# Root product of the graph-aggregation blocks moved from split F32R operands to a single fp32 matmul, with its buffers, semaphores and weight waits

A Trainium2 kernel in raw Bass, reviewed for correctness before it was run.

## The reference

~~~python
import numpy as np
import jax
import jax.numpy as jnp
def _softmax(x, axis=-1):
    return jax.nn.softmax(x, axis=axis)
def _gelu(x):
    return jax.nn.gelu(x, approximate=True)
def _silu(x):
    return jax.nn.silu(x)
def _sigmoid(x):
    return jax.nn.sigmoid(x)
def _layernorm(x, axis=-1, eps=1e-05):
    m = jnp.mean(x, axis=axis, keepdims=True)
    v = jnp.var(x, axis=axis, keepdims=True)
    return (x - m) / jnp.sqrt(v + eps)
def _scatter_add(tgt, idx, src, axis=0):
    return tgt.at[idx].add(src)
def _segment_sum(src, seg, n):
    return jax.ops.segment_sum(src, seg, n)
kernel_name = 'mk_gnn_resnorm_d4_gnn_r16_afad52'
def setup_inputs(seed: int=0):
    np.random.seed(seed)
    _w = jnp.asarray
    def _rec_inputs():
        import jax
        import jax.numpy as jnp
        _gk = jax.random.key(seed)
        x = -0.0002928 + 1 * jax.random.normal(jax.random.fold_in(_gk, 1), (3125, 256), jnp.float32)
        _s = jax.random.randint(jax.random.fold_in(_gk, 2), (25000,), 0, 3125, jnp.int32)
        _d = jax.random.randint(jax.random.fold_in(_gk, 3), (25000,), 0, 3125, jnp.int32)
        _loop = jnp.arange(3125, dtype=jnp.int32)
        src = jnp.concatenate([_s, _d, _loop])
        dst = jnp.concatenate([_d, _s, _loop])
        _o = jnp.argsort(dst, stable=True)
        src = src[_o]
        dst = dst[_o]
        edge_attr_128 = -1.52775e-05 + 0.999936 * jax.random.normal(jax.random.fold_in(_gk, 12), (53125, 128), jnp.float32)
        return (x, src, dst, edge_attr_128)
    x, src, dst, edge_attr_128 = _rec_inputs()
    def _L0_gnn_setup():
        import jax, jax.numpy as jnp
        import numpy as np
        N_NODES = 1024
        N_EDGES = 16384
        D_NODE = 256
        D_EDGE = 128
        OUT_DIM = 256
        N_LAYERS = 3
        def _auto_mlp_dims(inp_dim, out_dim, n_layers):
            dims = np.logspace(np.log(inp_dim), np.log(out_dim), n_layers + 1, base=np.e)
            return [int(d) for d in np.round(dims)[1:]]
        def _segment_mean(data, seg, num_segments):
            s = jax.ops.segment_sum(data, seg, num_segments=num_segments, indices_are_sorted=True)
            c = jax.ops.segment_sum(jnp.ones((data.shape[0], 1), data.dtype), seg, num_segments=num_segments, indices_are_sorted=True)
            return s / jnp.maximum(c, 1.0)
        key = jax.random.key(seed)
        ks = jax.random.split(key, 12)
        n_embed = jax.random.normal(ks[0], (N_NODES, D_NODE), dtype=jnp.float32)
        e_embed = jax.random.normal(ks[1], (N_EDGES, D_EDGE), dtype=jnp.float32)
        senders = jnp.sort(jax.random.randint(ks[2], (N_EDGES,), 0, N_NODES))
        receivers = jax.random.randint(ks[3], (N_EDGES,), 0, N_NODES)
        dims = _auto_mlp_dims(2 * D_NODE, OUT_DIM, N_LAYERS)
        in_dims = [2 * D_NODE] + dims[:-1]
        params = {}
        for i, (di, do) in enumerate(zip(in_dims, dims)):
            params[f'W{i}'] = jax.random.normal(ks[4 + i], (di, do), dtype=jnp.float32) / np.sqrt(di)
            params[f'b{i}'] = jnp.zeros((do,), dtype=jnp.float32)
        params['Wg'] = jax.random.normal(ks[10], (D_EDGE, dims[-1]), dtype=jnp.float32) / np.sqrt(D_EDGE)
        return dict(n_embed=n_embed, e_embed=e_embed, senders=senders, receivers=receivers, **params)
    _L0_gnn_all = _L0_gnn_setup()
    _L0_gnn_in = {k: v for k, v in _L0_gnn_all.items() if k in ('W0', 'b0', 'W1', 'b1', 'W2', 'b2', 'Wg')}
    del _L0_gnn_all
    def _L1_gnn_setup():
        import jax, jax.numpy as jnp
        import numpy as np
        N_NODES = 3125
        N_EDGES = 50000
        D = 256
        def gcn_conv(x, edge_index, W, b, n_nodes):
            loops = jnp.arange(n_nodes, dtype=edge_index.dtype)
            src = jnp.concatenate([edge_index[0], loops])
            dst = jnp.concatenate([edge_index[1], loops])
            deg = jax.ops.segment_sum(jnp.ones_like(dst, dtype=x.dtype), dst, num_segments=n_nodes)
            dinv = jnp.where(deg > 0, jax.lax.rsqrt(deg), 0.0)
            norm = dinv[src] * dinv[dst]
            h = x @ W
            msg = h[src] * norm[:, None]
            out = jax.ops.segment_sum(msg, dst, num_segments=n_nodes)
            return out + b
        key = jax.random.key(seed)
        k1, k2, k3, k4 = jax.random.split(key, 4)
        x = jax.random.normal(k1, (N_NODES, D), dtype=jnp.float32)
        edge_index = jax.random.randint(k2, (2, N_EDGES), 0, N_NODES, dtype=jnp.int64)
        s = 1.0 / np.sqrt(D)
        W1 = jax.random.normal(k3, (D, D), dtype=jnp.float32) * s
        W2 = jax.random.normal(k4, (D, D), dtype=jnp.float32) * s
        b1 = jnp.zeros((D,), dtype=jnp.float32)
        b2 = jnp.zeros((D,), dtype=jnp.float32)
        return {'x': x, 'edge_index': edge_index, 'W1': W1, 'b1': b1, 'W2': W2, 'b2': b2}
    _L1_gnn_all = _L1_gnn_setup()
    _L1_gnn_in = {k: v for k, v in _L1_gnn_all.items() if k in ('W1', 'b1', 'W2', 'b2')}
    del _L1_gnn_all
    def _L2_gnn_setup():
        import jax, jax.numpy as jnp
        import numpy as np
        N_NODES = 3125
        N_EDGES = 50000
        D_IN = 256
        D_HID = 256
        D_OUT = 256
        def _sage_conv(x, src, dst, Wl, bl, Wr, num_nodes):
            msg = x[src]
            agg = jax.ops.segment_sum(msg, dst, num_segments=num_nodes)
            deg = jax.ops.segment_sum(jnp.ones((src.shape[0],), x.dtype), dst, num_segments=num_nodes)
            mean = agg / jnp.maximum(deg, 1.0)[:, None]
            return jnp.einsum('nd,od->no', mean, Wl) + bl + jnp.einsum('nd,od->no', x, Wr)
        key = jax.random.key(seed)
        ks = jax.random.split(key, 12)
        x = jax.random.normal(ks[0], (N_NODES, D_IN), dtype=jnp.float32)
        edge_index = jax.random.randint(ks[1], (2, N_EDGES), 0, N_NODES, dtype=jnp.int32)
        def lin(k, dout, din):
            return jax.random.normal(k, (dout, din), dtype=jnp.float32) * (1.0 / np.sqrt(din))
        return {'x': x, 'edge_index': edge_index, 'W1l': lin(ks[2], D_HID, D_IN), 'b1l': jnp.zeros((D_HID,), jnp.float32), 'W1r': lin(ks[3], D_HID, D_IN), 'W2l': lin(ks[4], D_HID, D_HID), 'b2l': jnp.zeros((D_HID,), jnp.float32), 'W2r': lin(ks[5], D_HID, D_HID), 'W3l': lin(ks[6], D_OUT, D_HID), 'b3l': jnp.zeros((D_OUT,), jnp.float32), 'W3r': lin(ks[7], D_OUT, D_HID)}
    _L2_gnn_all = _L2_gnn_setup()
    _L2_gnn_in = {k: v for k, v in _L2_gnn_all.items() if k in ('W1l', 'b1l', 'W1r', 'W2l', 'b2l', 'W2r', 'W3l', 'b3l', 'W3r')}
    del _L2_gnn_all
    def _L3_gnn_setup():
        import jax, jax.numpy as jnp
        import numpy as np
        N_NODES = 6250
        IN_FEATS = 256
        OUT_FEATS = 256
        N_EDGES = 200000
        key = jax.random.key(seed)
        k1, k2, k3, k4 = jax.random.split(key, 4)
        x = jax.random.normal(k1, (N_NODES, IN_FEATS), dtype=jnp.float32)
        edge_index = jax.random.randint(k2, (2, N_EDGES), 0, N_NODES, dtype=jnp.int64)
        scale = 1.0 / np.sqrt(IN_FEATS)
        W = jax.random.uniform(k3, (IN_FEATS, OUT_FEATS), dtype=jnp.float32, minval=-scale, maxval=scale)
        b = jax.random.uniform(k4, (OUT_FEATS,), dtype=jnp.float32, minval=-scale, maxval=scale)
        return {'x': x, 'edge_index': edge_index, 'W': W, 'b': b}
    _L3_gnn_all = _L3_gnn_setup()
    _L3_gnn_in = {k: v for k, v in _L3_gnn_all.items() if k in ('W', 'b')}
    del _L3_gnn_all
    return {'x': x, 'src': src, 'dst': dst, 'edge_attr_128': edge_attr_128, 'L0_gnn_W0': _L0_gnn_in['W0'], 'L0_gnn_b0': _L0_gnn_in['b0'], 'L0_gnn_W1': _L0_gnn_in['W1'], 'L0_gnn_b1': _L0_gnn_in['b1'], 'L0_gnn_W2': _L0_gnn_in['W2'], 'L0_gnn_b2': _L0_gnn_in['b2'], 'L0_gnn_Wg': _L0_gnn_in['Wg'], 'L1_gnn_W1': _L1_gnn_in['W1'], 'L1_gnn_b1': _L1_gnn_in['b1'], 'L1_gnn_W2': _L1_gnn_in['W2'], 'L1_gnn_b2': _L1_gnn_in['b2'], 'L2_gnn_W1l': _L2_gnn_in['W1l'], 'L2_gnn_b1l': _L2_gnn_in['b1l'], 'L2_gnn_W1r': _L2_gnn_in['W1r'], 'L2_gnn_W2l': _L2_gnn_in['W2l'], 'L2_gnn_b2l': _L2_gnn_in['b2l'], 'L2_gnn_W2r': _L2_gnn_in['W2r'], 'L2_gnn_W3l': _L2_gnn_in['W3l'], 'L2_gnn_b3l': _L2_gnn_in['b3l'], 'L2_gnn_W3r': _L2_gnn_in['W3r'], 'L3_gnn_W': _L3_gnn_in['W'], 'L3_gnn_b': _L3_gnn_in['b']}
def reference(x, src, dst, edge_attr_128, L0_gnn_W0, L0_gnn_b0, L0_gnn_W1, L0_gnn_b1, L0_gnn_W2, L0_gnn_b2, L0_gnn_Wg, L1_gnn_W1, L1_gnn_b1, L1_gnn_W2, L1_gnn_b2, L2_gnn_W1l, L2_gnn_b1l, L2_gnn_W1r, L2_gnn_W2l, L2_gnn_b2l, L2_gnn_W2r, L2_gnn_W3l, L2_gnn_b3l, L2_gnn_W3r, L3_gnn_W, L3_gnn_b):
    import jax
    import jax.numpy as jnp
    def _L0_gnn_ref(n_embed, e_embed, senders, receivers, W0, b0, W1, b1, W2, b2, Wg):
        import jax, jax.numpy as jnp
        import numpy as np
        N_NODES = 1024
        N_EDGES = 16384
        D_NODE = 256
        D_EDGE = 128
        OUT_DIM = 256
        N_LAYERS = 3
        def _auto_mlp_dims(inp_dim, out_dim, n_layers):
            dims = np.logspace(np.log(inp_dim), np.log(out_dim), n_layers + 1, base=np.e)
            return [int(d) for d in np.round(dims)[1:]]
        def _segment_mean(data, seg, num_segments):
            s = jax.ops.segment_sum(data, seg, num_segments=num_segments, indices_are_sorted=True)
            c = jax.ops.segment_sum(jnp.ones((data.shape[0], 1), data.dtype), seg, num_segments=num_segments, indices_are_sorted=True)
            return s / jnp.maximum(c, 1.0)
        h = jnp.concatenate([n_embed[senders], n_embed[receivers]], axis=-1)
        h = jnp.tanh(h @ W0 + b0)
        h = jnp.tanh(h @ W1 + b1)
        h = h @ W2 + b2
        h = h * (e_embed @ Wg)
        return _segment_mean(h, senders, n_embed.shape[0])
    def _L1_gnn_ref(x, edge_index, W1, b1, W2, b2):
        import jax, jax.numpy as jnp
        import numpy as np
        N_NODES = 3125
        N_EDGES = 50000
        D = 256
        def gcn_conv(x, edge_index, W, b, n_nodes):
            loops = jnp.arange(n_nodes, dtype=edge_index.dtype)
            src = jnp.concatenate([edge_index[0], loops])
            dst = jnp.concatenate([edge_index[1], loops])
            deg = jax.ops.segment_sum(jnp.ones_like(dst, dtype=x.dtype), dst, num_segments=n_nodes)
            dinv = jnp.where(deg > 0, jax.lax.rsqrt(deg), 0.0)
            norm = dinv[src] * dinv[dst]
            h = x @ W
            msg = h[src] * norm[:, None]
            out = jax.ops.segment_sum(msg, dst, num_segments=n_nodes)
            return out + b
        n = x.shape[0]
        out = gcn_conv(x, edge_index, W1, b1, n)
        out = jax.nn.relu(out)
        out = out + gcn_conv(x, edge_index, W2, b2, n)
        return out
    def _L2_gnn_ref(x, edge_index, W1l, b1l, W1r, W2l, b2l, W2r, W3l, b3l, W3r):
        import jax, jax.numpy as jnp
        import numpy as np
        N_NODES = 3125
        N_EDGES = 50000
        D_IN = 256
        D_HID = 256
        D_OUT = 256
        def _sage_conv(x, src, dst, Wl, bl, Wr, num_nodes):
            msg = x[src]
            agg = jax.ops.segment_sum(msg, dst, num_segments=num_nodes)
            deg = jax.ops.segment_sum(jnp.ones((src.shape[0],), x.dtype), dst, num_segments=num_nodes)
            mean = agg / jnp.maximum(deg, 1.0)[:, None]
            return jnp.einsum('nd,od->no', mean, Wl) + bl + jnp.einsum('nd,od->no', x, Wr)
        src, dst = (edge_index[0], edge_index[1])
        n = x.shape[0]
        h = _sage_conv(x, src, dst, W1l, b1l, W1r, n)
        h = jax.nn.relu(h)
        h = _sage_conv(h, src, dst, W2l, b2l, W2r, n)
        h = jax.nn.relu(h)
        h = _sage_conv(h, src, dst, W3l, b3l, W3r, n)
        return h
    def _L3_gnn_ref(x, edge_index, W, b):
        import jax, jax.numpy as jnp
        import numpy as np
        N_NODES = 6250
        IN_FEATS = 256
        OUT_FEATS = 256
        N_EDGES = 200000
        n = x.shape[0]
        row = edge_index[0]
        col = edge_index[1]
        h = x @ W + b
        agg = jax.ops.segment_sum(h[col], row, num_segments=n)
        deg = jax.ops.segment_sum(jnp.ones((edge_index.shape[1],), dtype=h.dtype), row, num_segments=n)
        inv_deg = jnp.where(deg > 0, 1.0 / jnp.where(deg > 0, deg, 1.0), 0.0)
        return agg * inv_deg[:, None]
    edge_index = jnp.stack([src, dst])
    x = _layernorm(x + _L0_gnn_ref(x, edge_attr_128, src, dst, L0_gnn_W0, L0_gnn_b0, L0_gnn_W1, L0_gnn_b1, L0_gnn_W2, L0_gnn_b2, L0_gnn_Wg), axis=-1)
    x = _layernorm(x + _L1_gnn_ref(x, edge_index, L1_gnn_W1, L1_gnn_b1, L1_gnn_W2, L1_gnn_b2), axis=-1)
    x = _layernorm(x + _L2_gnn_ref(x, edge_index, L2_gnn_W1l, L2_gnn_b1l, L2_gnn_W1r, L2_gnn_W2l, L2_gnn_b2l, L2_gnn_W2r, L2_gnn_W3l, L2_gnn_b3l, L2_gnn_W3r), axis=-1)
    x = _layernorm(x + _L3_gnn_ref(x, edge_index, L3_gnn_W, L3_gnn_b), axis=-1)
    return x
_drawn_inputs = setup_inputs
def setup_inputs(seed=0):
    import zlib
    import numpy as np
    out = dict(_drawn_inputs(seed))
    spreads = {'L0_gnn_b0': (0.0, 0.692),
     'L0_gnn_b1': (0.0, 0.443),
     'L0_gnn_b2': (0.0, 0.356),
     'L1_gnn_b1': (0.0, 0.1),
     'L1_gnn_b2': (0.0, 0.1),
     'L2_gnn_b1l': (0.0, 0.1),
     'L2_gnn_b2l': (0.0, 0.1),
     'L2_gnn_b3l': (0.0, 0.1)}
    factors = {}
    for name, (base, spread) in spreads.items():
        noise = np.random.default_rng([zlib.crc32(name.encode()), seed]).standard_normal(out[name].shape)
        drawn = base * np.exp(spread * noise) if base else spread * noise
        out[name] = jnp.asarray(drawn.astype(out[name].dtype))
    for name, factor in factors.items():
        out[name] = (out[name] * factor).astype(out[name].dtype)
    return out
~~~

## The kernel before

This version passed the check below.

Parts that the change does not touch are left out, as marked.

~~~python
from contextlib import ExitStack
import concourse.bass as bass
from concourse import mybir
F32 = mybir.dt.float32
F32R = mybir.dt.float32r
BF16 = mybir.dt.bfloat16
I32 = mybir.dt.int32
ALU = mybir.AluOpType
ACT = mybir.ActivationFunctionType
P = 128
NODES = 3125
T = 25
NP = P * T
D = 256
KD = D // P
C = 128
GC = 4
G = 104
EP = G * GC * C
H1 = 416
H1F = H1 // P
H1R = H1 - H1F * P
H1T, H1Q = H1F + 1, 3 * H1R
LOW = slice(2 * H1R, H1Q)
H2, H2T, H2P = 324, 3, 108
SW = D + 1
MW = D + 2
B = 5
TB = T // B
BW = TB * P
NW = BW // 2
HB = 2 * B
EXACT = 2048
OB = 16
ON = G * GC // OB
CELLS = NP * NP
EPS = 1e-5
ZERO_AT = (0, 2, 4)
ZW = 13 * SW
def wait(eng, sem, value):
    if not (isinstance(value, int) and value <= 0):
        eng.wait_ge(sem, value)
class Chain:
    def __init__(self, eng, sem):
        self.eng, self.sem, self.base, self.n = eng, sem, 0, 0
    def start(self, base):
# ... lines 47 to 50 left out
    def note(self, ins):
        self.n += 1
        ins.then_inc(self.sem, 1)
    def settle(self):
        wait(self.eng, self.sem, self.base + self.n)
def stand_alone(eng, s_up):
    eng.sem_inc(s_up)
# ... lines 58 to 68 left out
def build(nc, xT, x, src_col, dst_col, edge_T, W0, b0, W1, b1, W2b, Wg, gW, gb1, gb2, Wl, bl, Wr, W3, b3, out):
    ctx = ExitStack()
    with ctx:
        def sb(name, shape, dt=F32, c=ctx):
            return c.enter_context(nc.sbuf_tensor(name, shape, dt))
        def sem(name, c=ctx):
            return c.enter_context(nc.semaphore(name))
        def dram(name, shape):
            return nc.dram_tensor(name, shape, F32)
# ... lines 78 to 81 left out
        counts_v = counts[0:CELLS, :].rearrange("(b p a c) o -> b p a (c o)", b=HB, p=P, a=T)
        x_v = x.rearrange("(p a) c -> p a c", p=P)
        out_v = out.rearrange("(p a) c -> p a c", a=T)
        psum = [ctx.enter_context(nc.psum_tensor(f"bank{i}", [P, 512], F32)) for i in range(8)]
        s_up = sem("s_up")
        ident = sb("ident", [P, P])
        degree = sb("degree", [P, T])
        ones_row = sb("ones_row", [P, T])
        cnt_src = sb("cnt_src", [P, T])
        inv_src = sb("inv_src", [P, T])
        inv_dst = sb("inv_dst", [P, T])
        dinv = sb("dinv", [P, T])
        def split_product(pe, out, lhs, rhs, first, last):
            (lh, ll), (rh, rl) = lhs, rhs
            pe.matmul(out, lh.bitcast(F32R), rh.bitcast(F32R), start=first, stop=False)
            pe.matmul(out, lh.bitcast(F32R), rl.bitcast(F32R), start=False, stop=False)
            return pe.matmul(out, ll.bitcast(F32R), rh.bitcast(F32R), start=False, stop=last)
        with ExitStack() as ec:
            def esb(name, shape, dt=F32):
                return sb(name, shape, dt, ec)
            def esem(name):
                return sem(name, ec)
            lower = esb("lower", [P, P])
            src_i = esb("src_i", [P, G * GC], I32)
            dst_i = esb("dst_i", [P, G * GC], I32)
            cells = esb("cells", [P, G * GC, 2])
            digits = esb("digits", [P, G * GC, 2])
            iota_p = esb("iota_p", [P, P])
            trash = esb("trash", [P, 2])
# ... lines 111 to 123 left out
            with ExitStack() as sc:
# ... lines 125 to 153 left out
                def _(sp):
# ... lines 155 to 158 left out
                    def load(n, j):
                        sp.dma_start(xt[:, j], xT_v[:, :, bass.ds(n * P, P)]).then_inc(s_xt[j], 16)
                    def body(b):
                        for j in range(TB):
# ... lines 163 to 177 left out
                def _(pe):
                    pe.wait_ge(s_w, 32)
                    def degrees(n, slot):
                        pe.wait_ge(s_oh, n + 1)
                        for c in range(OB):
                            mm = pe.matmul(psum[6][:, 0:T], oh_p[:, slot, c], oh_t[:, slot, c],
                                           start=(isinstance(n, int) and n == 0 and c == 0),
                                           stop=(isinstance(n, int) and n == ON - 1 and c == OB - 1),
                                           skip_group_check=True)
                        mm.then_inc(s_deg, 1)
                    def body(b):
                        for j in range(TB):
# ... lines 190 to 417 left out
                    body(None, g)
                pool.wait_ge(s_sums, 16 * G * GC)
                pool.wait_ge(s_cnt, 16 * G * GC)
            @blk.tensor
            def _(pe):
                def transposes(g, c):
                    n = g * GC + c
                    pe.wait_ge(s_add, n + 1)
                    wait(pe, s_th1, n - 1)
                    for k in range(H1T):
                        mm = pe.transpose(bT[c % 2][:, k * C:(k + 1) * C], pre1[:, c, k * P:(k + 1) * P], ident[:])
                    mm.then_inc(s_T, 1)
                def first(g, m):
                    wait(pe, s_th2, H2T * g + m - 1 if m == 2 else H2T * g)
                    cols = slice(m * H2P, (m + 1) * H2P)
                    for k in range(H1F):
                        split_product(pe, bH[m % 2][0:H2P, :], (w1h[:, k, cols], w1l[:, k, cols]),
                                          (hidden1h[:, k], hidden1l[:, k]), k == 0, False)
                    pe.matmul(bH[m % 2][0:H2P, :], w1h[0:H1Q, H1F, cols].bitcast(F32R),
                              hidden1h[0:H1Q, H1F].bitcast(F32R), start=False, stop=True).then_inc(s_L1, 1)
                def second(g, c):
                    if c >= 2:
                        pe.wait_ge(s_gt, (g - 1) * GC + c - 1)
                    e = slice(c * C, (c + 1) * C)
                    for k in range(H2T):
                        split_product(pe, bO[c % 2][:, 0:D], (hidden2h[:, k, e], hidden2l[:, k, e]),
                                      (w2h[:, k], w2l[:, k]), k == 0, k == H2T - 1)
                    pe.matmul(bO[c % 2][:, D:2 * D], eT[:, e], wg[:], start=True, stop=True).then_inc(s_L2, 1)
                def body(g, front, back):
                    if front:
                        transposes(g, 0)
                        transposes(g, 1)
                    if back:
                        pe.wait_ge(s_ks, g)
                        wait(pe, s_sev, (g - 1) * GC)
                        for c in range(GC):
                            for s in range(2):
                                at = (c % 2) * 2 * C + s * C
                                mm = pe.transpose(bM[c // 2][:, at:at + C],
                                                  keys[:, c, s:s + 1].broadcast_to([P, P]), ident[:])
                            mm.then_inc(s_MR, 1)
                    if front:
                        transposes(g, 2)
# ... lines 461 to 489 left out
            def _(act):
                act.wait_ge(s_one, 4)
                def body(g, front, back):
                    def gated_out(c):
                        n = (g - 1) * GC + c
                        act.wait_ge(s_L2, n + 1)
                        wait(act, s_msg, n - GC + 1)
                        act.copy(gated[:, c], bO[c % 2][:, :]).then_inc(s_gt, 1)
                    if front:
                        wait(act, s_L1, H2T * g)
                        wait(act, s_lo1, GC * g)
                        for c in range(GC):
# ... lines 502 to 507 left out
                            act.activation(hidden1[:, :, e], src, ACT.Tanh)
                            act.activation(hidden1h[:, :, e].bitcast(F32R), src, ACT.Tanh).then_inc(s_th1, 1)
                    if back:
                        for c in range(1 if front else 0, GC):
# ... lines 512 to 514 left out
                        for c in range(GC):
                            act.wait_ge(s_msg, (g - 1) * GC + c + 1)
                            act.copy(msgh[:, c, 0:D].bitcast(F32R), msg[:, c]).then_inc(s_him, 1)
                    def second_tanh(m):
                        rows = H2P - 1 if m == H2T - 1 else H2P
# ... lines 520 to 528 left out
                    if back:
                        for c in range(GC):
                            n = (g - 1) * GC + c
                            act.wait_ge(s_S, n + 1)
                            wait(act, s_sums, 16 * (n - GC + 1))
                            act.copy(msum[:, c], bS[c][:, 0:SW]).then_inc(s_sev, 1)
                    if front:
                        second_tanh(H2T - 1)
                edge_loop(act, body)
            @blk.vector
            def _(v):
# ... lines 540 to 576 left out
                def body(g, front, back, more=2):
# ... lines 578 to 585 left out
                    for c in range(GC):
                        if back:
                            compare(g, c)
                        if front:
# ... lines 590 to 597 left out
                            v.tensor_tensor(hidden1h[LOW, H1F, e].bitcast(F32R), hidden1[LOW, H1F, e],
                                            hidden1h[LOW, H1F, e], ALU.subtract).then_inc(s_lo1, 1)
                    if back:
                        ch.start((g - 1) * per_group)
# ... lines 602 to 608 left out
                        for c in range(GC):
                            n = (g - 1) * GC + c
                            v.wait_ge(s_him, n + 1)
                            v.tensor_tensor(msgl[:, c, 0:D].bitcast(F32R), msg[:, c], msgh[:, c, 0:D],
                                            ALU.subtract).then_inc(s_lom, 1)
                        v.wait_ge(s_M, g * GC)
                        ch.link(v.tensor_scalar(later[:], before[:], 0.5, None, ALU.is_ge))
# ... lines 616 to 619 left out
                    if front:
                        for m in range(H2T):
# ... lines 622 to 629 left out
                            v.tensor_tensor(hidden2l[0:rows_m, m].bitcast(F32R), hidden2[0:rows_m, m],
                                            hidden2h[0:rows_m, m], ALU.subtract).then_inc(s_lo2, 1)
                    else:
                        cells_out()
                v.memset(msgh[:], 1.0).then_inc(s_one, 1)
                v.memset(msgl[:], 0.0).then_inc(s_one, 1)
                v.memset(hidden2h[:], 1.0).then_inc(s_one, 1)
                v.memset(hidden2l[:], 0.0).then_inc(s_one, 1)
                sender_rows(0)
                receiver_rows(0)
                adds(0, range(GC))
                v.wait_ge(s_one, 4)
                body(0, True, False)
                body(1, True, True)
                with v.Fori(2, G - 2) as g:
                    body(g, True, True)
                body(G - 2, True, True, 1)
                body(G - 1, True, True, 0)
                body(G, False, True, 0)
        parts = [sb(f"parts{i}", [P, 2, T, D]) for i in range(2)]
        high, low = [p[:, 0] for p in parts], [p[:, 1] for p in parts]
        own = sb("own", [P, T, D])
        R = sb("R", [P, T, D])
        hst = sb("hst", [P, TB, D])
        stats = sb("stats", [P, TB, 6])
        mv = sb("mv", [P, TB, 2])
        rstd = sb("rstd", [P, TB])
        w_l = sb("w_l", [P, KD, 2 * D])
        bias_r = sb("bias_r", [P, D])
        many = sb("many", [1, 1], I32)
        def flat(X, t):
            return X[:, bass.ds(t, 1), :].rearrange("p a c -> p (a c)")
        with ExitStack() as lc:
            tab = (parts[1][:].rearrange("p z a c -> p (z a c)")[:, 0:T * SW]
                   .rearrange("p (a w) -> p a w", w=SW))
            xs = sb("xs", [P, TB, D], c=lc)
            hT = sb("hT", [P, 2, KD, P], c=lc)
            tmp = sb("tmp", [P, TB, D], c=lc)
            bias_l = sb("bias_l", [P, 2, D], c=lc)
            most = sb("most", [P, 4], c=lc)
            names1 = "wt v v2 sq h x cp tr xt rm r mx mt".split()
            tmp2 = sb("own_part", [P, TB, D], c=lc)
            N1 = {n: sem("n_" + n, lc) for n in names1}
            n_t = [sem(f"n_t{j}", lc) for j in range(2)]
            bU, bMost, bV = psum[0:TB], psum[5], psum[6:8]
            block = lc.enter_context(nc.Block())
            def norm_loop(eng, body):
                body(0)
                with eng.Fori(1, B) as b:
# ... lines 679 to 686 left out
            def _(act):
                act.dma_start(w_l[:], gW.rearrange("(k p) n -> p k n", p=P)).then_inc(N1["wt"], 16)
                for q, row in enumerate((gb1, gb2)):
                    act.dma_start(bias_l[:, q], row.broadcast_to([P, D])).then_inc(N1["wt"], 16)
                act.wait_ge(N1["sq"], 1)
                act.activation(dinv[:], dinv[:], ACT.Sqrt).then_inc(N1["sq"], 1)
                def body(b):
                    act.wait_ge(N1["sq"], 2 * b + 3)
                    act.activation(rstd[:], rstd[:], ACT.Sqrt).then_inc(N1["sq"], 1)
                    for i in range(TB + 1):
                        n = b * TB + i
                        if i < TB:
                            act.wait_ge(N1["h"], n + 1)
                            wait(act, N1["r"], n - TB + 1)
                            d = dinv[:, bass.ds(n, 1)]
                            act.activation(xs[:, i], hst[:, i], ACT.Copy, scale=d).then_inc(N1["x"], 1)
                            act.activation(flat(high[0], n).bitcast(F32R), hst[:, i], ACT.Copy, scale=d
                                           ).then_inc(N1["cp"], 1)
                        if i >= 1:
                            act.wait_ge(N1["tr"], n)
                            wait(act, N1["rm"], n - 1 if i == 1 else n - 2)
                            act.copy(hT[:, (i - 1) % 2], bV[(i - 1) % 2][:, 0:D].rearrange("p (k n) -> p k n", k=KD)
                                     ).then_inc(N1["xt"], 1)
                norm_loop(act, body)
            @block.tensor
            def _(pe):
                pe.wait_ge(N1["wt"], 48)
                pe.wait_ge(N1["mx"], 1)
                pe.transpose(bMost[0:1, 0:P], most[:, 0:1], ident[:]).then_inc(N1["mt"], 1)
                def tr(n, i):
                    pe.wait_ge(N1["x"], n + 1)
                    wait(pe, N1["xt"], n if i == 0 else n - 1)
                    for k in range(KD):
                        mm = pe.transpose(bV[i % 2][:, k * P:(k + 1) * P], xs[:, i, k * P:(k + 1) * P], ident[:])
                    mm.then_inc(N1["tr"], 1)
                def rm(n, i):
                    pe.wait_ge(N1["xt"], n + 1)
                    wait(pe, N1["r"], n - TB + 1)
                    for k in range(KD):
                        mm = pe.matmul(bU[i][:, :], hT[:, i % 2, k], w_l[:, k], start=(k == 0), stop=(k == KD - 1))
                    mm.then_inc(N1["rm"], 1)
                def body(b):
                    for i in range(TB + 1):
# ... lines 730 to 735 left out
            def _(v):
                ch = Chain(v, N1["v"])
                ch.link(v.tensor_scalar(dinv[:], degree[:], 1.0, None, ALU.add))
                v.tensor_scalar(dinv[:], dinv[:], 1.0, None, ALU.max).then_inc(N1["sq"], 1)
                v.wait_ge(N1["sq"], 2)
                ch.link(v.reciprocal(dinv[:], dinv[:]))
                ch.link(v.tensor_scalar(inv_dst[:], degree[:], 1.0, None, ALU.max))
# ... lines 743 to 747 left out
                ch.link(v.tensor_copy(many[:], most[0:1, 2:3]))
                v.wait_ge(N1["wt"], 48)
                v.wait_ge(n_t[0], 32)
                first, per, own_per = ch.n, 3 * TB + 3, TB
                def means(b):
# ... lines 753 to 769 left out
                    v.tensor_scalar(rstd[:], mv[:, :, 1:2].rearrange("p a o -> p (a o)"), EPS, None, ALU.add
                                    ).then_inc(N1["sq"], 1)
                def own_parts(b):
                    own_ch.start(b * own_per)
                    for i in range(TB):
                        m = b * TB + i
                        d = dinv[:, bass.ds(m, 1)]
                        v.wait_ge(N1["rm"], m + 1)
                        own_ch.note(v.scalar_tensor_tensor(tmp2[:, i], bU[i][:, D:2 * D], d, bias_l[:, 1],
                                                           ALU.mult, ALU.add))
                        v.scalar_tensor_tensor(flat(R, m), bU[i][:, 0:D], d, bias_l[:, 0], ALU.mult, ALU.add)
                        own_ch.settle()
                        v.tensor_tensor(flat(own, m), tmp2[:, i], hst[:, i], ALU.add)
                        v.wait_ge(N1["cp"], m + 1)
                        v.tensor_tensor(flat(low[0], m).bitcast(F32R), xs[:, i], flat(high[0], m),
                                        ALU.subtract).then_inc(N1["r"], 1)
                def norms(b):
                    v.wait_ge(N1["sq"], 2 * b + 4)
                    stand_alone(v, s_up)
                    ch.link(v.reciprocal(rstd[:], rstd[:]))
                    for i in range(TB):
                        v.tensor_scalar(hst[:, i], tmp[:, i], mv[:, i, 0:1], rstd[:, i:i + 1],
                                        ALU.subtract, ALU.mult).then_inc(N1["h"], 1)
                own_ch = Chain(v, N1["v2"])
                means(0)
                norms(0)
                v.wait_ge(n_t[1], 32 * (B - 1))
                with v.Fori(1, B) as b:
                    means(b)
                    own_parts(b - 1)
                    ch.start(first + b * per)
                    ch.n = per - 1
                    norms(b)
                own_parts(B - 1)
        ring = sb("ring", [P, B, TB, NW])
        S = {n: sem("a_" + n) for n in "wt wh wl xl pc g ev lin u tr xt rm r h cp sq vc v2 vt".split()}
        s_A = [sem(f"a_A{i}") for i in range(B)]
        wview = lambda W: W.rearrange("(k p) n -> p k n", p=P)
        with ExitStack() as ac:
            aggT = sb("aggT", [P, KD, BW], c=ac)
            hTh, hTl = (sb(n, [P, 2, KD, P], c=ac) for n in ("hTh", "hTl"))
            w_rh, w_rl = (sb(n, [P, KD, D], c=ac) for n in ("w_rh", "w_rl"))
            tmp = sb("tmp1", [P, D], c=ac)
            PLAN = [[("lin", 0)], [("lin", 1)], [("tr", 0)], [("lin", 2), ("rm", 0)], [("tr", 1)],
                    [("lin", 3), ("rm", 1)], [("tr", 2)], [("lin", 4), ("rm", 2)], [("tr", 3)],
                    [("rm", 3), ("tr", 4)], [("rm", 4)]]
            def aggregate(k, kind, src, dst, w_left, w_right, b_right):
                b_off, t_off = k * B, k * T
                UW = 2 * D if kind == "gcn" else D
                norm = kind != "sage"
                links = {"gcn": 6, "sage": 1, "last": 5}[kind]
                links_off = sum(T * n for n in (6, 1, 1)[:k])
                roots_off = 2 * T * min(k, 1)
                Xh, Xl, Yh, Yl = high[src], low[src], high[dst], low[dst]
                banks, bU, bV = psum[0:4], psum[4:6], psum[6:8]
                with nc.Block() as block:
                    @block.sync
                    def _(sp):
                        def body(hb, k=k):
                            m = HB * k + hb
                            for i in range(B):
                                if i < B - 1:
                                    wait(sp, S["pc"], (m - 1) * (B - 1) + i + 1)
                                else:
                                    wait(sp, S["g"], 2 * m)
# ... lines 835 to 843 left out
                    def _(pe):
                        def tile_steps(b, i, what):
                            n = t_off + (b - 1) * TB + i
                            before = 1 if i == 0 else 2
                            if what == "lin":
                                wait(pe, S["h"], n - before + 1)
                                for h in range(KD):
                                    mm = pe.matmul(bU[i % 2][:, 0:UW], aggT[:, h, i * P:(i + 1) * P],
                                                   w_l[:, h, 0:UW], start=(h == 0), stop=(h == KD - 1))
                                mm.then_inc(S["lin"], 1)
                            elif what == "tr":
                                pe.wait_ge(S["h"], n + 1)
                                wait(pe, S["r"], n - before + 1)
                                for h in range(KD):
                                    mm = pe.transpose(bV[i % 2][:, h * P:(h + 1) * P],
                                                      hst[:, i, h * P:(h + 1) * P], ident[:])
                                mm.then_inc(S["tr"], 1)
                            else:
                                pe.wait_ge(S["xl"], n + 1)
                                for h in range(KD):
                                    mm = split_product(pe, bV[i % 2][:, D:2 * D], (hTh[:, i % 2, h], hTl[:, i % 2, h]),
                                                       (w_rh[:, h], w_rl[:, h]), h == 0, h == KD - 1)
                                mm.then_inc(S["rm"], 1)
                        def sums(b, w, i, dt):
                            pe.wait_ge(s_A[i], 16 * (2 * (b_off + b) + w + 1))
                            for a in range(TB):
                                for h in range(KD):
                                    q = 2 * w + h
                                    first, last = i == 0 and a == 0, i == B - 1 and a == TB - 1
                                    if first:
                                        wait(pe, S["ev"], 4 * (b_off + b - 1) + q + 1)
                                    for part in (Xh, Xl):
                                        mm = pe.matmul(banks[q][:, 0:NW],
                                                       part[:, TB * i + a, h * P:(h + 1) * P].bitcast(dt),
                                                       ring[:, i, a].bitcast(dt),
                                                       start=first and part is Xh, stop=last and part is Xl)
                                    if last:
                                        mm.then_inc(S["g"], 1)
                            if i < B - 1:
                                mm.then_inc(S["pc"], 1)
                        def body(b, front, back, dt):
                            if back:
                                pe.wait_ge(S["wl"], k + 1)
                                pe.wait_ge(S["ev"], 4 * (b_off + b))
                            for piece, steps in enumerate(PLAN):
                                if front and piece < HB:
                                    sums(b, piece // B, piece % B, dt)
                                if back:
                                    for what, i in steps:
                                        tile_steps(b, i, what)
                        def blocks(dt):
                            body(0, True, False, dt)
                            body(1, True, True, dt)
                            with pe.Fori(2, B) as b:
                                body(b, True, True, dt)
                            body(B, False, True, dt)
                        exact = pe.value_load(many[0:1, 0:1], min_val=0, max_val=1)
                        with pe.If(exact < 1):
                            blocks(F32R)
                        with pe.Else():
                            blocks(F32)
                    @block.scalar
                    def _(act):
                        act.dma_start(w_l[:, :, 0:UW], w_left).then_inc(S["wt"], 16)
                        act.dma_start(hst[:, 0:KD], w_right).then_inc(S["wt"], 16)
                        act.dma_start(bias_r[:], b_right.broadcast_to([P, D])).then_inc(S["wt"], 16)
                        act.wait_ge(S["wt"], 48 * (k + 1))
                        act.copy(w_rh[:].bitcast(F32R), hst[:, 0:KD]).then_inc(S["wh"], 1)
                        def copies(b, quarters):
                            wait(act, S["lin"], t_off + TB * b)
                            for q in quarters:
                                act.wait_ge(S["g"], 4 * (b_off + b) + q + 1)
                                w, h = q // 2, q % 2
                                act.copy(aggT[:, h, w * NW:(w + 1) * NW], banks[q][:, 0:NW]).then_inc(S["ev"], 1)
                        def body(b, front, back):
                            if back:
                                for i in range(B + 1):
                                    if i == B and front:
                                        copies(b, (0, 1))
                                    n = t_off + (b - 1) * TB + i
                                    t = (b - 1) * TB + i
                                    if i < B:
                                        if norm:
                                            act.wait_ge(S["sq"], roots_off + 2 * t + 1)
                                            act.activation(rstd[:, i:i + 1], rstd[:, i:i + 1], ACT.Sqrt
                                                           ).then_inc(S["sq"], 1)
                                        act.wait_ge(S["h"], n + 1)
                                        if kind == "gcn":
                                            act.copy(flat(own, t), hst[:, i])
                                        if kind == "last":
                                            act.copy(flat(own, t), hst[:, i]).then_inc(S["cp"], 1)
                                        else:
                                            act.copy(flat(Yh, t).bitcast(F32R), hst[:, i]).then_inc(S["cp"], 1)
                                    if i >= 1:
                                        act.wait_ge(S["tr"], n)
                                        wait(act, S["rm"], n - 1 if i == 1 else n - 2)
                                        act.copy(hTh[:, (i - 1) % 2].bitcast(F32R),
                                                 bV[(i - 1) % 2][:, 0:D].rearrange("p (k n) -> p k n", k=KD)
                                                 ).then_inc(S["xt"], 1)
                            if front:
                                if not back:
                                    copies(b, (0, 1))
                                copies(b, (2, 3))
                        body(0, True, False)
                        body(1, True, True)
                        with act.Fori(2, B) as b:
                            body(b, True, True)
                        body(B, False, True)
                    @block.vector
                    def _(v):
                        ch, rch = Chain(v, S["vc"]), Chain(v, S["v2"])
                        v.wait_ge(S["wh"], k + 1)
                        v.tensor_tensor(w_rl[:].bitcast(F32R), hst[:, 0:KD], w_rh[:], ALU.subtract).then_inc(S["wl"], 1)
                        def body(b):
                            for i in range(B + 2):
                                n = t_off + (b - 1) * TB + i
                                t = (b - 1) * TB + i
                                if i < B:
                                    U, out_t = bU[i % 2], hst[:, i]
                                    ch.start(links_off + t * links)
                                    v.wait_ge(S["lin"], n + 1)
                                    wait(v, S["tr"], n - TB + 1)
                                    wait(v, S["cp"], n - TB + 1)
                                    wait(v, S["vt"], n - TB + 1)
                                    wait(v, S["h"], n)
                                    if kind == "gcn":
# ... lines 970 to 980 left out
                                    if norm:
                                        ch.link(v.bn_stats(stats[:, i], tmp[:]))
                                        stand_alone(v, s_up)
                                        ch.link(v.bn_aggr(mv[:, i], stats[:, i]))
                                        v.tensor_scalar(rstd[:, i:i + 1], mv[:, i, 1:2], EPS, None, ALU.add
                                                        ).then_inc(S["sq"], 1)
                                        v.wait_ge(S["sq"], roots_off + 2 * t + 2)
                                        stand_alone(v, s_up)
                                        ch.link(v.reciprocal(rstd[:, i:i + 1], rstd[:, i:i + 1]))
                                        v.tensor_scalar(out_t, tmp[:], mv[:, i, 0:1], rstd[:, i:i + 1],
                                                        ALU.subtract, ALU.mult).then_inc(S["h"], 1)
                                    else:
                                        v.tensor_scalar(out_t, tmp[:], 0.0, None, ALU.max).then_inc(S["h"], 1)
                                    assert ch.n == links
                                if 1 <= i <= B:
                                    j = (i - 1) % 2
                                    v.wait_ge(S["xt"], n)
                                    v.tensor_tensor(hTl[:, j].bitcast(F32R),
                                                    bV[j][:, 0:D].rearrange("p (k n) -> p k n", k=KD), hTh[:, j],
                                                    ALU.subtract).then_inc(S["xl"], 1)
                                if i >= 2:
                                    t, j = t - 2, i - 2
                                    V = bV[j % 2][:, D:2 * D]
                                    v.wait_ge(S["cp"], n - 1)
                                    v.wait_ge(S["rm"], n - 1)
                                    if kind == "last":
                                        rch.start(2 * t)
                                        v.tensor_tensor(flat(Yh, t).bitcast(F32R), V, bias_r[:], ALU.add
                                                        ).then_inc(S["v2"], 1)
                                        wait(v, S["tr"], n - 1)
                                        v.tensor_tensor(hst[:, j], V, bias_r[:], ALU.add).then_inc(S["v2"], 1)
                                        v.wait_ge(S["v2"], 2 * t + 2)
                                        v.tensor_tensor(flat(Yl, t).bitcast(F32R), hst[:, j], flat(Yh, t),
                                                        ALU.subtract).then_inc(S["vt"], 1)
                                        v.wait_ge(S["vt"], n - 1)
                                        v.tensor_copy(stats[:, j, 0:1], mv[:, j, 0:1]).then_inc(S["r"], 1)
                                    else:
                                        v.tensor_tensor(flat(Yl, t).bitcast(F32R), hst[:, j], flat(Yh, t),
                                                        ALU.subtract).then_inc(S["vt"], 1)
                                        v.tensor_tensor(flat(R, t), V, bias_r[:], ALU.add).then_inc(S["r"], 1)
                        body(1)
# ... lines 1022 to 1028 left out
        with ExitStack() as fc:
# ... lines 1030 to 1038 left out
            QN = (T + 3) // 4
# ... lines 1040 to 1050 left out
            def _(sp):
                def load(n, z):
                    wait(sp, f["tr"], QN * (n - 1))
                    sp.dma_start(rows[:, z].rearrange("p (b c) -> p b c", b=HB),
                                 rows_v[:, bass.ds(n, 1), :, :].rearrange("p a b c -> p (a b) c")
# ... lines 1056 to 1058 left out
            def _(pool):
                def store(n, z):
                    pool.wait_ge(f["h"], n + 1)
                    pool.dma_start(out_v[:, bass.ds(n, 1), :].rearrange("p a c -> p (a c)"),
                                   hst[0:NODES // T, z]).then_inc(f_o[z], 16)
                pairs(pool, store)
                pool.wait_ge(f_o[0], 16 * (T // 2 + 1))
                pool.wait_ge(f_o[1], 16 * (T // 2))
            @block.tensor
            def _(pe):
                def products(n, z, q, AT, dt):
                    if q == 0:
                        pe.wait_ge(f["ev"], QN * (n + 1))
                        wait(pe, f["rd"], n - 1)
                    for s in range(4 * q, min(4 * q + 4, T)):
# ... lines 1074 to 1076 left out
                    if q == QN - 1:
                        mm.then_inc(f["mm"], 1)
                def turn(n, z, q):
                    if q == 0:
                        if isinstance(n, int):
                            pe.wait_ge(f_A[z], 16 * (n // 2 + 1))
                    wait(pe, f["ev"], QN * n + (q - 2 if q < 3 else q - 3))
                    for s in range(4 * q, min(4 * q + 4, T)):
                        mm = pe.transpose(psum[q % 4][:, (s - 4 * q) * P:(s - 4 * q + 1) * P],
                                          rows[:, z, s * P:(s + 1) * P], ident[:])
                    mm.then_inc(f["tr"], 1)
                def tiles(AT, dt):
                    def body(n, z, before=True):
# ... lines 1090 to 1161 left out
def kernel(x, src, dst, edge_attr_128, **w):
# ... lines 1163 to 1196 left out
    a = {n: nc.dram_tensor("in_" + n, v.shape, mybir.dt.from_np(v.dtype), kind="ExternalInput").ap()
         for n, v in arrays.items()}
    out = nc.dram_tensor("out", (NODES, D), F32, kind="ExternalOutput").ap()
# ... lines 1200 to 1205 left out
~~~

## The change

The aggregation blocks compute the root term `x @ Wr` with ordinary fp32 matmuls instead of three F32R products over high and low parts. The transposed tile goes into one shared `hT`, the right-hand weights land in their own `w_r`, and PE waits directly on the copy and on the weight DMAs. This removes the high/low tiles, a DVE subtraction per tile, the weight split at block start and three semaphores. `split_product` moves back next to its only remaining users in the edge phase.

~~~diff
--- before.py
+++ after.py
@@ -90,13 +90,8 @@
         cnt_src = sb("cnt_src", [P, T])
         inv_src = sb("inv_src", [P, T])
         inv_dst = sb("inv_dst", [P, T])
         dinv = sb("dinv", [P, T])
-        def split_product(pe, out, lhs, rhs, first, last):
-            (lh, ll), (rh, rl) = lhs, rhs
-            pe.matmul(out, lh.bitcast(F32R), rh.bitcast(F32R), start=first, stop=False)
-            pe.matmul(out, lh.bitcast(F32R), rl.bitcast(F32R), start=False, stop=False)
-            return pe.matmul(out, ll.bitcast(F32R), rh.bitcast(F32R), start=False, stop=last)
         with ExitStack() as ec:
             def esb(name, shape, dt=F32):
                 return sb(name, shape, dt, ec)
             def esem(name):
@@ -426,22 +421,27 @@
                     wait(pe, s_th1, n - 1)
                     for k in range(H1T):
                         mm = pe.transpose(bT[c % 2][:, k * C:(k + 1) * C], pre1[:, c, k * P:(k + 1) * P], ident[:])
                     mm.then_inc(s_T, 1)
+                def split_product(out, lhs, rhs, first, last):
+                    (lh, ll), (rh, rl) = lhs, rhs
+                    pe.matmul(out, lh.bitcast(F32R), rh.bitcast(F32R), start=first, stop=False)
+                    pe.matmul(out, lh.bitcast(F32R), rl.bitcast(F32R), start=False, stop=False)
+                    return pe.matmul(out, ll.bitcast(F32R), rh.bitcast(F32R), start=False, stop=last)
                 def first(g, m):
                     wait(pe, s_th2, H2T * g + m - 1 if m == 2 else H2T * g)
                     cols = slice(m * H2P, (m + 1) * H2P)
                     for k in range(H1F):
-                        split_product(pe, bH[m % 2][0:H2P, :], (w1h[:, k, cols], w1l[:, k, cols]),
-                                          (hidden1h[:, k], hidden1l[:, k]), k == 0, False)
+                        split_product(bH[m % 2][0:H2P, :], (w1h[:, k, cols], w1l[:, k, cols]),
+                                      (hidden1h[:, k], hidden1l[:, k]), k == 0, False)
                     pe.matmul(bH[m % 2][0:H2P, :], w1h[0:H1Q, H1F, cols].bitcast(F32R),
                               hidden1h[0:H1Q, H1F].bitcast(F32R), start=False, stop=True).then_inc(s_L1, 1)
                 def second(g, c):
                     if c >= 2:
                         pe.wait_ge(s_gt, (g - 1) * GC + c - 1)
                     e = slice(c * C, (c + 1) * C)
                     for k in range(H2T):
-                        split_product(pe, bO[c % 2][:, 0:D], (hidden2h[:, k, e], hidden2l[:, k, e]),
+                        split_product(bO[c % 2][:, 0:D], (hidden2h[:, k, e], hidden2l[:, k, e]),
                                       (w2h[:, k], w2l[:, k]), k == 0, k == H2T - 1)
                     pe.matmul(bO[c % 2][:, D:2 * D], eT[:, e], wg[:], start=True, stop=True).then_inc(s_L2, 1)
                 def body(g, front, back):
                     if front:
@@ -650,21 +650,22 @@
         high, low = [p[:, 0] for p in parts], [p[:, 1] for p in parts]
         own = sb("own", [P, T, D])
         R = sb("R", [P, T, D])
         hst = sb("hst", [P, TB, D])
+        hT = sb("hT", [P, 2, KD, P])
         stats = sb("stats", [P, TB, 6])
         mv = sb("mv", [P, TB, 2])
         rstd = sb("rstd", [P, TB])
         w_l = sb("w_l", [P, KD, 2 * D])
+        w_r = sb("w_r", [P, KD, D])
         bias_r = sb("bias_r", [P, D])
         many = sb("many", [1, 1], I32)
         def flat(X, t):
             return X[:, bass.ds(t, 1), :].rearrange("p a c -> p (a c)")
         with ExitStack() as lc:
             tab = (parts[1][:].rearrange("p z a c -> p (z a c)")[:, 0:T * SW]
                    .rearrange("p (a w) -> p a w", w=SW))
             xs = sb("xs", [P, TB, D], c=lc)
-            hT = sb("hT", [P, 2, KD, P], c=lc)
             tmp = sb("tmp", [P, TB, D], c=lc)
             bias_l = sb("bias_l", [P, 2, D], c=lc)
             most = sb("most", [P, 4], c=lc)
             names1 = "wt v v2 sq h x cp tr xt rm r mx mt".split()
@@ -801,15 +802,13 @@
                     ch.n = per - 1
                     norms(b)
                 own_parts(B - 1)
         ring = sb("ring", [P, B, TB, NW])
-        S = {n: sem("a_" + n) for n in "wt wh wl xl pc g ev lin u tr xt rm r h cp sq vc v2 vt".split()}
+        S = {n: sem("a_" + n) for n in "wt pc g ev lin u tr xt rm r h cp sq vc v2 vt".split()}
         s_A = [sem(f"a_A{i}") for i in range(B)]
         wview = lambda W: W.rearrange("(k p) n -> p k n", p=P)
         with ExitStack() as ac:
             aggT = sb("aggT", [P, KD, BW], c=ac)
-            hTh, hTl = (sb(n, [P, 2, KD, P], c=ac) for n in ("hTh", "hTl"))
-            w_rh, w_rl = (sb(n, [P, KD, D], c=ac) for n in ("w_rh", "w_rl"))
             tmp = sb("tmp1", [P, D], c=ac)
             PLAN = [[("lin", 0)], [("lin", 1)], [("tr", 0)], [("lin", 2), ("rm", 0)], [("tr", 1)],
                     [("lin", 3), ("rm", 1)], [("tr", 2)], [("lin", 4), ("rm", 2)], [("tr", 3)],
                     [("rm", 3), ("tr", 4)], [("rm", 4)]]
@@ -858,12 +857,12 @@
                                     mm = pe.transpose(bV[i % 2][:, h * P:(h + 1) * P],
                                                       hst[:, i, h * P:(h + 1) * P], ident[:])
                                 mm.then_inc(S["tr"], 1)
                             else:
-                                pe.wait_ge(S["xl"], n + 1)
+                                pe.wait_ge(S["xt"], n + 1)
                                 for h in range(KD):
-                                    mm = split_product(pe, bV[i % 2][:, D:2 * D], (hTh[:, i % 2, h], hTl[:, i % 2, h]),
-                                                       (w_rh[:, h], w_rl[:, h]), h == 0, h == KD - 1)
+                                    mm = pe.matmul(bV[i % 2][:, D:2 * D], hT[:, i % 2, h], w_r[:, h],
+                                                   start=(h == 0), stop=(h == KD - 1))
                                 mm.then_inc(S["rm"], 1)
                         def sums(b, w, i, dt):
                             pe.wait_ge(s_A[i], 16 * (2 * (b_off + b) + w + 1))
                             for a in range(TB):
@@ -882,9 +881,9 @@
                             if i < B - 1:
                                 mm.then_inc(S["pc"], 1)
                         def body(b, front, back, dt):
                             if back:
-                                pe.wait_ge(S["wl"], k + 1)
+                                pe.wait_ge(S["wt"], 48 * (k + 1))
                                 pe.wait_ge(S["ev"], 4 * (b_off + b))
                             for piece, steps in enumerate(PLAN):
                                 if front and piece < HB:
                                     sums(b, piece // B, piece % B, dt)
@@ -904,12 +903,10 @@
                             blocks(F32)
                     @block.scalar
                     def _(act):
                         act.dma_start(w_l[:, :, 0:UW], w_left).then_inc(S["wt"], 16)
-                        act.dma_start(hst[:, 0:KD], w_right).then_inc(S["wt"], 16)
+                        act.dma_start(w_r[:], w_right).then_inc(S["wt"], 16)
                         act.dma_start(bias_r[:], b_right.broadcast_to([P, D])).then_inc(S["wt"], 16)
-                        act.wait_ge(S["wt"], 48 * (k + 1))
-                        act.copy(w_rh[:].bitcast(F32R), hst[:, 0:KD]).then_inc(S["wh"], 1)
                         def copies(b, quarters):
                             wait(act, S["lin"], t_off + TB * b)
                             for q in quarters:
                                 act.wait_ge(S["g"], 4 * (b_off + b) + q + 1)
@@ -936,9 +933,9 @@
                                             act.copy(flat(Yh, t).bitcast(F32R), hst[:, i]).then_inc(S["cp"], 1)
                                     if i >= 1:
                                         act.wait_ge(S["tr"], n)
                                         wait(act, S["rm"], n - 1 if i == 1 else n - 2)
-                                        act.copy(hTh[:, (i - 1) % 2].bitcast(F32R),
+                                        act.copy(hT[:, (i - 1) % 2],
                                                  bV[(i - 1) % 2][:, 0:D].rearrange("p (k n) -> p k n", k=KD)
                                                  ).then_inc(S["xt"], 1)
                             if front:
                                 if not back:
@@ -951,10 +948,9 @@
                         body(B, False, True)
                     @block.vector
                     def _(v):
                         ch, rch = Chain(v, S["vc"]), Chain(v, S["v2"])
-                        v.wait_ge(S["wh"], k + 1)
-                        v.tensor_tensor(w_rl[:].bitcast(F32R), hst[:, 0:KD], w_rh[:], ALU.subtract).then_inc(S["wl"], 1)
+                        v.wait_ge(S["wt"], 48 * (k + 1))
                         def body(b):
                             for i in range(B + 2):
                                 n = t_off + (b - 1) * TB + i
                                 t = (b - 1) * TB + i
@@ -991,14 +987,8 @@
                                                         ALU.subtract, ALU.mult).then_inc(S["h"], 1)
                                     else:
                                         v.tensor_scalar(out_t, tmp[:], 0.0, None, ALU.max).then_inc(S["h"], 1)
                                     assert ch.n == links
-                                if 1 <= i <= B:
-                                    j = (i - 1) % 2
-                                    v.wait_ge(S["xt"], n)
-                                    v.tensor_tensor(hTl[:, j].bitcast(F32R),
-                                                    bV[j][:, 0:D].rearrange("p (k n) -> p k n", k=KD), hTh[:, j],
-                                                    ALU.subtract).then_inc(S["xl"], 1)
                                 if i >= 2:
                                     t, j = t - 2, i - 2
                                     V = bV[j % 2][:, D:2 * D]
                                     v.wait_ge(S["cp"], n - 1)
~~~

## The check

The check is the build for the chip, then a run in the instruction-level simulator with its race detector on. The run must end, and the outputs must be finite and agree with the reference within bounds. The ways it can end:

A. it passes
B. a data race: two accesses to the same memory (SBUF, PSUM or DRAM) that nothing orders, a PSUM bank conflict among them
C. a semaphore race: a wait that different increments can meet, or an increment or clear that is not ordered with a wait and can change what the wait sees
D. deadlock or hang: instructions wait on each other for ever, whether the build finds the cycle, the simulator stops, or the run times out
E. NaN or inf turns up in an output or on the way
F. wrong values: finite, but they differ from the reference by more than the check allows
G. a read of memory that was never written or still holds another tile's data, or an access out of bounds
H. the build refuses the kernel: no space, an operand or instruction that the hardware rules do not allow, or a check of the builder such as low-precision accumulation
I. the chip stops the program with an error

## The review, before the run

**Weights.** ACT issues three DMAs per block, 16 each on `S["wt"]`. PE waits `48 * (k + 1)` in `body` whenever `back` is set, before any `lin` or `rm`. DVE waits for the same total before reading `bias_r`. That value is the full sum of all increments so far, so no partial count can meet it. ACT no longer waits, but it reads none of the three buffers. The next block's DMA into `w_r` is ordered after the previous block's `rm` by the block boundary. `w_l` and `bias_r` already rely on that boundary.

**`hst`.** It no longer stages the weights. Its first DVE write in a block therefore has one hazard fewer.

**`hT`, RAW.** ACT increments `xt` once per tile. For tile n, PE waits `S["xt"], n + 1`, which is exactly that copy.

**`hT`, WAR.** When ACT copies tile m = n-1, it waits `rm >= m` for slot 0 at the start of a block row, and `rm >= m-1` otherwise. TB is 5, so tile 0's buffer was last used by the preceding tile 4, and the full wait covers it. Tile 1's buffer was last used by the preceding tile 3, which is m-3 and also covered. Later tiles need m-2, and `m-1` increments include it. For k = 0 the first wait is skipped, and the block boundary covers the use in the norm block.

**PSUM banks `bV`.** A `tr` writes columns 0:D, ACT reads them, `rm` writes D:2D after `xt`, and DVE reads V after `rm` and increments `r`. The next `tr` on that bank waits `r >= n` for i = 0, otherwise `r >= n-1`, so DVE has left the bank. Removing the DVE read of columns 0:D removes an accessor and leaves no read unordered. Each `rm` group opens with `start=(h == 0)` after the transpose was consumed.

**Ordering lost with the DVE `xt` wait.** Reuse of `hst[:, i]` still has its own `tr`, `cp`, `vt` and `h` waits. The read of `hst[:, j]` at i = B+1 follows the `cp` wait for tile 4, and ACT's copy itself waited for `h`. Nothing needed `xl` transitively.

**Deadlock.** `rm0` needs ACT's i = 1 step. That step needs tile 1's `h`, hence `lin1`, which PE issues earlier. The pattern repeats: `rm1` needs tile 2's `h`, and `lin2` precedes it. ACT's `copies(b, (0, 1))` before the tile 4 copy needs `lin4` and the first-window sums, both issued before `rm4`. The new wait graph has edges removed and only direct waits added: PE's on `xt`, and PE's and DVE's on the weights.

**Shapes and numerics.** `hT[:, i % 2, h]` is 128x128 and `w_r[:, h]` is 128x256. The output is 256 fp32 columns, half a bank. Plain fp32 is no less accurate than the split and is what `lin` already uses.

**Leftover names.** No shown line still uses `hTh`, `hTl`, `w_rh`, `w_rl`, `wh`, `wl` or `xl`. The edge-phase calls match the new `split_product` signature, and `pe` comes from the closure.

**Space.** This deserves the least trust. The Trainium skill's SBUF page gives about 208 KiB usable per partition, 212,992 bytes.
- Persistent tensors through `many` come to about 169,250 bytes, which is 4,096 more than before.
- The norm block adds about 17,400 bytes and reaches about 186,700.
- With `ring` (32,000), `aggT` (5,120) and `tmp1` (1,024), the aggregation peak is about 207,400, down from about 211,500.
- The final phase now starts near 201,250, leaving about 11,700 bytes where it had about 15,800.

Its allocations are not shown. A fresh double `rows` (25,600) could not have fitted before under this limit, so large buffers there are probably views of idle storage. A fresh 12,800-byte tile would be the one bad case.

Chances: A 89%, B 2%, C 1%, D 1%, E 0.5%, F 1%, G 0.5%, H 5%, I 0%.

Forecast: A

## The result

The version passed the check.

## Which parts matter

Each of these was run through the same check:

- the change without its part at lines 805 to 865 (from `S = {n: sem("a_" + n) for n in "wt wh wl xl pc g ev lin u tr xt rm r h`) of the kernel before: was refused by the build ("AssertionError: ran out of SBUF while allocating tensor w_rl (dt.float32[128, 2, 256]); need 2048B, have 96B (base=229248, top=229344) /   line 1192, in kernel: build(nc, a["xT"], a["x"], a["src_col"], a["dst_col"], a["edge_T"], a["W0"], a["b0"], a["W1"], a["b1"], /   line 812, in build: w_rh, w_rl = (sb(n, [P, KD, D], c=ac) for n in ("w_rh", "w_rl"))")

## Why

The result is a pass, and the one run with a part left out decides the matter of space. It does not decide ordering, which rests on the code and on the full run with the race detector on.

**Space.** The change makes `hT` and `w_r` persistent, 2,048 bytes each per partition. It pays for them by removing `hTh`, `hTl`, `w_rh` and `w_rl` from the `ac` scope, 8,192 bytes. With the part at lines 805 to 865 left out, both sets exist and the build stops at `w_rl`: "need 2048B, have 96B (base=229248, top=229344)".

The rest follows by arithmetic. Take off the 6,144 bytes of `hTh`, `hTl` and `w_rh`, then add 1,024 for `tmp1`: the aggregation scope ends at 224,128, with 5,216 bytes free. The kernel before, without the persistent pair, had about 1,120 free. So the two persistent tiles, 4,096 bytes, would not have fitted beside the four old ones.

**Lifetime of `hT`.** It moved from `lc` to the outer scope. Left in `lc`, it would have been released before `ring` was allocated, and the two could have shared bytes (not run).

**Weights.** Three DMAs per block add 16 each. PE's `pe.wait_ge(S["wt"], 48 * (k + 1))` and the same wait on DVE ask for everything issued so far. PE reaches it before any `lin` or `rm`, because it stands under `if back:`. A smaller total, such as 32 per block, could have been met by other DMAs' partial counts with `w_r` still landing (not run).

**`hT` and its bank, forward.** `pe.wait_ge(S["xt"], n + 1)` waits for the ACT copy of tile n. That copy reads `bV[i % 2]` and fills `hT[:, i % 2]`, so one wait covers both the operand and the bank that `rm` then writes. With `n` in place of `n + 1`, PE could read an old `hT` slot and write the bank during ACT's read. A leftover wait on `xl` would have failed in Python, because the change drops that name from `S`; with the name kept and nothing incrementing it, the wait would never have been met. Neither was simulated: the left-out run still held the `xl` wait, but its build stopped at the allocation.

**`hT`, backward.** ACT waits `n - 1 if i == 1 else n - 2` on `rm`. For the copied tile m = n - 1 that means m increments at the start of a row and m - 1 otherwise. With TB = 5, slot 0 at a row start was last used by tile m - 1, which needs all m. The second copy of a row uses slot 1, last used by tile m - 3, and later copies need tile m - 2. The weaker wait covers both. The weaker `rm` wait at `i == 1` would not by itself have covered tile m - 1's matmul, which reads the same slot (not run).

**Bank reuse.** DVE reads `V` after `rm`, and its `r` increment follows that read. The next `tr` on the same bank waits on `r`. DVE's removed read of columns 0:D only takes an accessor away.

**Not settled.** No run removes a wait on its own, so the need for each is read from code. The size of the numerical error is not printed; the pass shows only that it is within bounds. The final phase's allocations are left out above; the pass shows that they fit.

## On a chip

The full-count waits on `S["wt"]` agree with the Trainium skill's page on DMA, which says that only the full increment means that all the data has landed, and PE and ACT take turns on each `bV` bank by the waits in the code. Nothing shown measures how fp32 matmuls on a chip round compared with the simulator, so the numerical margin there stays open.

## The review in hindsight

The forecast was right. The steps that decided it were matching `pe.wait_ge(S["xt"], n + 1)` to one ACT copy per tile, counting `hT` slot reuse across a row of five, and checking that 48 per block is the full weight count.

It put its least trust in space, and the left-out run shows that space is where this change is tight. Its tally held up: about 5,600 bytes free in the aggregation scope, against 5,216 worked out from the build message. The message's base lies about 16.7 KB above the tally at the same point. That agrees with the 16 KiB reserve the review had subtracted, plus a few hundred bytes of rounding or small tensors; the split is an inference.

Two small flaws remain. Its doubt about the final phase was sound, since the change leaves less room there than before, but it gave the aggregation peak without saying that the removals were needed. By its own figures, new persistent tiles plus all the old scoped ones come to about 215,600 bytes, over its limit of about 208 KiB, so removing the old tiles was necessary. It also called plain fp32 "no less accurate than the split" with no figure behind it; the passing run shows an error within the bounds, not that comparison.

## What to carry to other kernels

When a buffer moves from a scoped allocation to a persistent one, add up every later scope again, and count the tiles that the same change removes. Here 4,096 new bytes did not fit beside the 8,192 old ones that the change removes. When a step between producer and consumer is removed, point the consumer's wait at the increment of the producer that remains. Then check slot reuse across the row boundary. For DMA loads that can be in flight together on a shared semaphore, check that the wait asks for the full sum of every increment that can have been issued by then.
